# A change to a kernel

A Trainium2 kernel in Tile. Each change is traced through the code before it is run; then its result is given, and at the end why.

## The inputs

The reference program's inputs, by name, type and shape:

~~~text
L0_attn_x: float32 [16, 512, 128]
L0_attn_qkv_w: float32 [384, 128]
L0_attn_qkv_b: float32 [384]
L0_attn_proj_w: float32 [128, 128]
L0_attn_proj_b: float32 [128]
L0_ffn_router_w: float32 [160, 128]
L0_ffn_expert_bias: float32 [160]
L0_ffn_w_gate: float32 [160, 64, 128]
L0_ffn_w_down: float32 [160, 128, 64]
L0_ffn_w_gate_shared: float32 [64, 128]
L0_ffn_w_down_shared: float32 [128, 64]
L0_c: float32 [16, 128]
L0_wmod: float32 [128, 768]
~~~

## The kernel

This version passes the check below. Parts that the changes do not touch are left out, as marked.

~~~python
from contextlib import ExitStack
from collections import deque
from types import SimpleNamespace
import concourse.bass as bass
import concourse.tile as tile
from concourse import mybir
from concourse._compat import with_exitstack
FP = mybir.dt.float32
BF = mybir.dt.bfloat16
I32 = mybir.dt.int32
AF = mybir.ActivationFunctionType
ALU = mybir.AluOpType
AX = mybir.AxisListType
PSUM = bass.MemoryType.PSUM
SA, CA, GA, SB, CB, GB = range(6)
NB = 16
S = 512
D = 128
P = 128
NBLK = S // P
H = 16
HD = 8
HP = 32
GH = P // HP
NG = H // GH
NREP = 4
MROW = 96
VW = 168
E = 160
I = 64
NC = E * I // P
GROUPS = (6, 5, 3, 2)
TOPK = 8
FAR = 1e30
TINY = 1e-30
LAG = 5
PACE, PACE_SLOTS = 1.3, 0.8
AFTER, LATER, AHEAD, SLACK = 0.8, 4.0, 3.0, 3.0
URGENT = 3
EPS = 1e-5
TOPK_EPS = 1e-9
ROUTED = 2.5
SCALE = HD ** -0.5
def slot_blocks(batches):
    return TOPK * NBLK * batches + NC
NKM = slot_blocks(max(GROUPS))
def heads_of(v):
    return v[:, :, 0 : H * (HD + 1)].rearrange("p n (h e) -> p n h e", e=HD + 1)
@with_exitstack
def block_kernel(ctx: ExitStack, tc: tile.TileContext, t: dict, out: bass.AP):
    nc = tc.nc
    PE, SP = mybir.EngineType.PE, mybir.EngineType.SP
    ctx.enter_context(
        tc.manual_schedule(engines={PE, SP, mybir.EngineType.Activation, mybir.EngineType.DVE})
    )
    const = ctx.enter_context(tc.tile_pool(name="const", bufs=1))
    sb = ctx.enter_context(tc.tile_pool(name="sb", bufs=1))
    now = SimpleNamespace(ps=None, pairs=3)
    steps = Steps()
    vec, act = Counted(nc.vector, steps, "vec"), Counted(nc.scalar, steps, "act")
    def load(name, shape, dt=FP, rows=False, pool=const):
        dst = pool.tile(shape, dt, tag=name, name=name)
        nc.sync.dma_start(out=dst, in_=t[name].partition_broadcast(P) if rows else t[name])
        return dst
    def mm(out_, lhsT, rhs, start=True, stop=True, share=1):
        steps.last = nc.tensor.matmul(out_, lhsT=lhsT, rhs=rhs, start=start, stop=stop).ins
        n = 1
        for d in rhs.shape[1:]:
            n *= d
        steps.work(max(n, 64) * (4 if rhs.dtype == FP else 1) / share / 2400)
    def turned(out_, in_, ident):
        steps.last = nc.tensor.transpose(out_, in_, ident).ins
        steps.work(0.11 if in_.dtype == FP else 0.06)
    xs = {}
    def fetch_x(b):
        xs[b] = sb.tile([P, NBLK, D], FP, tag="x", name="x", bufs=5)
        nc.sync.dma_start(out=xs[b], in_=t["x"][b].rearrange("(n p) d -> p n d", p=P))
    fetch_x(0)
    with tc.tile_pool(name="pmod", bufs=1, space=PSUM) as pp, tc.tile_pool(
        name="smod", bufs=1
    ) as sp:
        mod = modulation(nc, t, const, pp, sp)
        wproj = load("wprojT", [D, D])
        bv, bproj = load("bv", [D, 1], pool=sp), load("bproj", [D, 1], pool=sp)
        bias_e = load("bias_e", [1, E], pool=sp)
        gated = const.tile([D, NB], FP, tag="gated", name="gated")
        pb_ = pp.tile([D, 1], FP)
        mm(pb_, wproj, bv)
        nc.vector.tensor_tensor(bproj, pb_, bproj, ALU.add)
        nc.vector.tensor_scalar(gated, mod[:, GA, :], bproj, None, ALU.mult)
        bias3 = const.tile([3, E], BF, tag="bias3", name="bias3")
        three_ = sp.tile([1, 3, E], BF)
# ... lines 93 to 99 left out
    sa = attn.enter_context(tc.tile_pool(name="attn", bufs=1))
    now.ps = attn.enter_context(tc.tile_pool(name="attn_ps", bufs=1, space=PSUM))
    c = SimpleNamespace(
        ident=load("ident", [P, P]),
        wqk=load("wqk", [D, 2, 2, D], pool=sa),
        bqk=load("bqk", [D, 2, 2], pool=sa),
        turn=load("turn", [D, 2, S], pool=sa),
        wv=load("wvT", [D, D], pool=sa),
        identb=load("identb", [P, P], BF),
        mask_q=load("mask_q", [P, 2, P], BF, pool=sa),
# ... lines 110 to 113 left out
    def load_rest():
        c.wrout = load("wroutT", [D, E])
        c.wgs = load("wgsT", [D, I])
        c.wds = load("wdsT", [I, D])
        c.bias_p = load("bias_p", [NC, 2])
        c.ones = load("ones", [P, 1])
        c.earlier = load("earlier", [P, P], BF)
        c.many = load("many", [1, P], BF)
        c.pairs = load("pairs", [NC, 2, NC])
        c.spread = load("spread", [NC, 2, E])
        c.table = load("table", [P, 2, NKM])
    eps = const.tile([P, 1], FP, tag="eps", name="eps")
    nc.vector.memset(eps, EPS)
    minus = const.tile([P, 1], FP, tag="minus", name="minus")
    nc.vector.memset(minus, -1.0)
    zeros = const.tile([P, 2, D], FP, tag="zeros", name="zeros")
    nc.vector.memset(zeros, 0.0)
    def bank2():
        return now.ps.tile([P, 2, S], FP, tag="s", name="s", bufs=now.pairs)
    def bank(shape=None, dt=FP):
        return now.ps.tile(shape or [P, S], dt, tag="o", name="o", bufs=1)
    stat = const.tile([P, 2, NB * NBLK, 2], FP, tag="stat", name="stat")
    def moments(kind, b, blocks):
        for j in blocks:
            six = sb.tile([P, 6], FP, tag="six", name="six", bufs=2)
            vec.bn_stats(six, xs[b][:, j, :])
            vec.bn_aggr(stat[:, kind, b * NBLK + j, :], six)
    def invert(kind, b):
        s = stat[:, kind, b * NBLK : (b + 1) * NBLK, 1]
        act.activation(s, s, AF.Ln, bias=eps)
        act.activation(s, s, AF.Exp, scale=-0.5)
    def offsets(kind, b):
        m = stat[:, kind, b * NBLK : (b + 1) * NBLK, 0]
        s = stat[:, kind, b * NBLK : (b + 1) * NBLK, 1]
        vec.scalar_tensor_tensor(m, m, -1.0, s, ALU.mult, ALU.mult)
    def normalize(y, kind, b):
        for j in range(NBLK):
            n = b * NBLK + j
            act.activation(
                y[:, j, :],
                xs[b][:, j, :],
                AF.Identity,
                bias=stat[:, kind, n, 0:1],
                scale=stat[:, kind, n, 1:2],
            )
    NO_SYNC = mybir.DependencyInfo(mybir.DependencyClass.NoSync, mybir.DependencyReason.DATA)
    SYNC = mybir.DependencyInfo(mybir.DependencyClass.Sync, mybir.DependencyReason.DATA)
    fence = const.tile([1, 8], FP, tag="fence", name="fence")
    behind = []
    def in_order(ins):
        if behind:
            tc.add_manual_dep(ins, behind[-1].name, NO_SYNC, reason="order of issue")
        behind.append(ins)
    def paced():
        mark = nc.gpsimd.memset(fence, 0.0).ins
        if steps.last is not None:
            tc.add_manual_dep(mark, steps.last.name, SYNC, reason="pace")
        in_order(mark)
    def side(op, *args):
        in_order(getattr(nc.gpsimd, op)(*args).ins)
        return LATER
    reps = []
    for i in range(NREP):
        pair = [
            sa.tile([P, GH, S], BF, tag=f"{side_}rep{i}", name=f"{side_}rep{i}") for side_ in "qk"
# ... lines 179 to 184 left out
    vs = [sa.tile([P, NBLK, VW], FP, tag=f"v{i}", name=f"v{i}") for i in range(3)]
# ... lines 186 to 190 left out
    def prepare(b):
# ... lines 192 to 198 left out
        xn = sa.tile([P, NBLK, D], FP, tag="xn", name="xn")
# ... lines 200 to 204 left out
        hT = sa.tile([D, S], FP, tag="hT", name="hT")
# ... lines 206 to 211 left out
    def rotate(b, side_, hT):
        pq = bank2()
        rot = sa.tile([P, 2, S], FP, tag="rot", name="rot", bufs=2)
# ... lines 215 to 228 left out
        three = sa.tile([P, 3, S], BF, tag="three", name="three", bufs=2)
# ... lines 230 to 235 left out
        to = parts[b % 3]
# ... lines 237 to 242 left out
        done[b] = done.get(b, 0) + 1
    def values(b, hT):
        pv = bank2()[:, 0, :].rearrange("p (j d) -> p j d", d=D)
        for j in range(NBLK):
            mm(pv[:, j, :], hT[:, j * P : (j + 1) * P], c.wv)
        act.copy(
            heads_of(vs[b % 3])[:, :, :, 0:HD], pv.rearrange("p j (h d) -> p j h d", d=HD)
        )
        done[b] = done.get(b, 0) + 1
        yield
    def fetch(gg):
        b, g = divmod(gg, NG)
        q, k = (rep[0 : 9 * HD].rearrange("r h t -> r (h t)") for rep in reps[gg % NREP])
        of = parts[b % 3]
        nc.sync.dma_start(out=k, in_=of[1, g].unsqueeze(1).broadcast_to([3 * HD, 3, GH * S]))
        for j in range(3):
            nc.sync.dma_start(out=q[3 * HD * j : 3 * HD * (j + 1)], in_=of[0, g])
# ... lines 260 to 288 left out
    def maxima(gg, heads, spans):
        if gg not in mins:
            mins[gg] = sa.tile([P, NBLK, GH], FP, tag="mins", name="mins", bufs=3)
        s = scores(gg, heads, spans, False)
        for i, c0 in spans:
            vec.tensor_reduce(
                mins[gg][:, i, heads.start : heads.stop],
                s[:, :, c0 : c0 + P * (i + 1)],
                AX.X,
                ALU.max,
                negate=True,
            )
    MAXIMA = (
# ... lines 302 to 307 left out
    def shift(gg):
        m = mins.pop(gg)
        ms = sa.tile([P, NBLK, 3, GH], BF, tag="ms", name="ms", bufs=2)
# ... lines 311 to 318 left out
        mT = sa.tile([3 * GH, S], BF, tag="mT", name="mT", bufs=2)
# ... lines 320 to 323 left out
    WEIGHTS = {0: (0, 0), 3: (1, 0), 1: (1, P), 2: (2, 0)}
    EXPS = (
# ... lines 326 to 331 left out
    pts = [
        sa.tile([P, GH, n], FP, tag=f"pT{i}", name=f"pT{i}") for i, n in enumerate((S, S, 2 * P))
    ]
    def exponentials(gg, heads, spans):
        s = scores(gg, heads, spans, True)
        pT = pts[WEIGHTS[spans[0][0]][0]]
        act.activation(pT[:, heads.start : heads.stop, :], s, AF.Exp, scale=SCALE)
    def weighted(gg, i, av):
        b, g = divmod(gg, NG)
# ... lines 341 to 351 left out
    def collect(g, avs, att):
# ... lines 353 to 356 left out
        rs = sb.tile([P, NBLK, GH], FP, tag="rs", name="rs")
        vec.reciprocal(rs, wide_[:, :, :, HD])
        n = HD * GH
        vec.tensor_tensor(
            att[:, :, g * n : (g + 1) * n].rearrange("p j (h d) -> p j h d", d=HD),
            wide_[:, :, :, 0:HD],
            rs.unsqueeze(3).broadcast_to([P, NBLK, GH, HD]),
            ALU.mult,
        )
    def project(b, att):
# ... lines 367 to 369 left out
        aT = sb.tile([D, S], FP, tag="gT", name="aT")
        act.copy(aT, pt)
        yield
        py = bank2()[:, 0, :]
        mm(py, c.wproj, aT)
        yT = sb.tile([D, S], FP, tag="gT", name="yT")
        act.activation(
            yT, py, AF.Identity, bias=gated[:, b : b + 1], scale=mod[:, GA, b : b + 1]
        )
        yield
        pt = bank2()[:, 0, :]
        for j in range(NBLK):
            turned(pt[:, j * P : (j + 1) * P], yT[:, j * P : (j + 1) * P], c.ident)
        vec.tensor_tensor(xs[b], xs[b], pt.rearrange("p (j d) -> p j d", d=D), ALU.add)
        nc.sync.dma_start(out=rest[b], in_=xs[b])
    rest = [tc.dram_tile([P, NBLK, D], FP, name=f"rest{b}") for b in range(NB)]
    rows = [tc.dram_tile([P, NBLK, D], FP, name=f"rows{b}") for b in range(NB)]
    class Group:
        def __init__(self, g):
            self.g, self.size, self.first = g, GROUPS[g], sum(GROUPS[:g])
            self.tb = NBLK * self.size
            self.nk = slot_blocks(self.size)
            self.nq = self.nk // 4
            self.scale = sb.tile([P, self.tb], FP, tag=f"scale{g}", name="scale")
            self.idx = sb.tile([P, self.tb, TOPK], I32, tag=f"idx{g}", name="idx")
            self.shift = sb.tile([P, self.nk, 2], FP, tag=f"shift{g}", name="shift")
            self.pid = sb.tile([1, self.nq, 9], I32, tag=f"pid{g}", name="pid")
            self.away = sb.tile(
                [P, -(-2 * self.nk // P), P], BF, tag=f"away{g}", name="away"
            )
            self.m, self.before = [], []
            self.xg = tc.dram_tile([self.nk * P, D], FP, name=f"xg{g}")
            self.yg = tc.dram_tile([self.nk * P, D], FP, name=f"yg{g}")
        def clear(self, k):
            view = self.xg.rearrange("(p n) d -> p n d", p=P)[:, k : k + 4, :]
            nc.sync.dma_start(
                out=view.rearrange("p (a n) d -> p a n d", a=2),
                in_=zeros.unsqueeze(1).broadcast_to([P, 2, 2, D]),
            )
    def route(gr, i):
        b = gr.first + i
        for j in range(0, NBLK, 2):
            moments(1, b, (j, j + 1))
            yield
# ... lines 414 to 417 left out
        row = sb.tile([P, 2, D], FP, tag="row", name="row")
        act.copy(row, pr)
        yield
        offsets(1, b)
        yield
        h = sb.tile([P, NBLK, D], FP, tag="h", name="h")
        normalize(h, 1, b)
        xs.pop(b)
        yield
        full = [P, NBLK, D]
        side("tensor_tensor", h, h, row[:, 1:2, :].broadcast_to(full), ALU.mult)
        yield side("tensor_tensor", h, h, row[:, 0:1, :].broadcast_to(full), ALU.add) + 1.5
        nc.sync.dma_start(out=rows[b], in_=h)
# ... lines 431 to 433 left out
        hT = sb.tile([D, S], FP, tag="hT2", name="hT2")
        act.copy(hT, pt)
        yield
        pl = bank2()[:, :, 0 : 2 * E]
        for j in range(NBLK):
            to = pl[:, j // 2, j % 2 * E : (j % 2 + 1) * E]
            mm(to, hT[:, j * P : (j + 1) * P], c.wrout, j % 2 == 0, False)
            mm(to, c.onesb[0:3, :], bias3, False, j % 2 == 1)
        key = sb.tile([P, NBLK, E], FP, tag="prob", name="prob")
        act.activation(
            key.rearrange("p (a j) e -> p a (j e)", a=2), pl, AF.Exp, scale=-1.0
        )
        act.activation(key, key, AF.Identity, bias=minus, scale=-1.0)
        yield
        top = sb.tile([P, NBLK, TOPK], FP, tag="top", name="top")
        for j in range(NBLK):
            vec.max(top[:, j, :], key[:, j, :])
            vec.match_replace(
                out=key[:, j, :], in_to_replace=top[:, j, :], in_values=key[:, j, :], imm_value=1.0
# ... lines 453 to 455 left out
        m = sb.tile([P, NBLK, E], BF, tag="m", name="m", bufs=max(GROUPS) + 2)
# ... lines 457 to 459 left out
        before = sb.tile([P, E], BF, tag="before", name="before", bufs=max(GROUPS) + 3)
        if i == 0:
            vec.memset(before, 0.0)
            gr.before.append(before)
            before = sb.tile([P, E], BF, tag="before", name="before", bufs=max(GROUPS) + 3)
        two = sb.tile([P, 2, E], BF, tag="two", name="two")
# ... lines 466 to 470 left out
        rs = gr.scale[:, i * NBLK : (i + 1) * NBLK]
        vec.reciprocal(top, top)
        vec.tensor_reduce(rs, top, AX.X, ALU.add, negate=True)
        vec.tensor_scalar(rs, rs, TOPK_EPS, None, ALU.add)
        vec.reciprocal(rs, rs)
        vec.tensor_scalar(rs, rs, ROUTED, None, ALU.mult)
    def place(gr):
        tmp = lambda shape, dt, tag: sb.tile(shape, dt, tag=tag, name=tag)
        nk = gr.nk
        pc = bank([NC, 2])
        for a in range(2):
            mm(
# ... lines 483 to 485 left out
            )
        num = tmp([NC, 6], FP, "num")
        whole = tmp([NC, 1], I32, "whole")
        vec.tensor_copy(num[:, 0:1], pc[:, 0:1])
        vec.tensor_tensor(num[:, 1:2], num[:, 0:1], pc[:, 1:2], ALU.add)
        vec.tensor_scalar(whole, num[:, 1:2], float(P - 1), None, ALU.add)
        vec.tensor_scalar(whole, whole, 7, None, ALU.arith_shift_right)
        vec.tensor_scalar(num[:, 2:3], whole, 1.0, None, ALU.max)
        blocks, slots = c.table[:, 0, :nk], c.table[:, 1, :nk]
        yield "o"
        pe = bank([NC, 2])
        for a in range(2):
            mm(pe[:, a : a + 1], c.pairs[:, a, :], num[:, 2:3])
        edge = tmp([NC, 2], FP, "edge")
        vec.tensor_copy(edge, pe)
        vec.tensor_scalar(num[:, 3:4], edge[:, 0:1], float(P), None, ALU.mult)
        vec.tensor_tensor(num[:, 4:5], num[:, 0:1], num[:, 3:4], ALU.add)
        vec.tensor_tensor(num[:, 5:6], num[:, 1:2], num[:, 3:4], ALU.add)
        yield "o"
        pb = bank([1, E])
        for n, col in enumerate((3, 0)):
            mm(pb, num[:, col : col + 1], c.spread[:, n, :], n == 0, n == 1)
        first = tmp([1, 2, E], I32, "first")
        digits = tmp([1, 2, E], BF, "digits")
        vec.tensor_scalar(first[:, 0, :], pb, 1.0, None, ALU.add)
# ... lines 511 to 513 left out
        yield "o"
        pair = tmp([NC, 2, NKM], FP, "of")
        ended, of = pair[:, 0, :nk], pair[:, 1, :nk]
        vec.tensor_scalar(ended, blocks[:NC, :], edge[:, 1:2], None, ALU.is_ge)
        vec.tensor_scalar(of, blocks[:NC, :], edge[:, 0:1], None, ALU.is_ge)
        vec.tensor_tensor(of, of, ended, ALU.subtract)
        yield "o"
        pp_ = bank([1, nk])
        mm(pp_, c.ones[:NC, :], ended)
        pid = gr.pid[:, : gr.nq, :]
        four = pp_.rearrange("o (q j) -> o q j", j=4)
        vec.tensor_scalar(pid[:, :, 1:5], four, float(NC - 1), None, ALU.min)
        vec.tensor_scalar(pid[:, :, 0:1], four[:, :, 0:1], float(NC - 4), None, ALU.min)
        vec.tensor_tensor(
            pid[:, :, 5:9],
            pid[:, :, 1:5],
            pid[:, :, 0:1].broadcast_to([1, gr.nq, 4]),
            ALU.subtract,
        )
        yield
        for i in range(gr.size):
            m = gr.m[i]
            eight = tmp([P, NBLK, TOPK], FP, "eight")
            key = tmp([P, NBLK, E], FP, "key")
            pk = bank2()[:, :, 0 : 2 * E]
            for j in range(NBLK):
# ... lines 540 to 542 left out
                for n, (w, r) in enumerate(terms):
                    to = pk[:, j // 2, j % 2 * E : (j % 2 + 1) * E]
                    mm(to, w, r, j % 2 == 0 and n == 0, j % 2 == 1 and n == len(terms) - 1)
            vec.tensor_tensor(
                key.rearrange("p (a j) e -> p a (j e)", a=2),
                pk,
                m.rearrange("p (a j) e -> p a (j e)", a=2),
                ALU.mult,
            )
            yield
            for j in range(NBLK):
                vec.max(eight[:, j, :], key[:, j, :])
            yield
            at = gr.idx[:, NBLK * i : NBLK * (i + 1), :]
            low = tmp([P, 2, NBLK, TOPK], I32, "low")
            vec.tensor_scalar(at, eight, 1.0, None, ALU.subtract)
            vec.tensor_scalar(low[:, 0], at, P - 1, 2, ALU.bitwise_and, ALU.logical_shift_left)
# ... lines 560 to 565 left out
        yield "o"
        lim = gr.shift[:, :nk, :]
        for a in range(2):
            pl = bank([P, nk])
            mm(pl, num[:, 4 + a : 5 + a].broadcast_to([NC, P]), of)
            vec.tensor_tensor(lim[:, :, a], pl, slots, ALU.is_gt)
            yield "o"
        vec.tensor_tensor(lim[:, :, 1], lim[:, :, 1], lim[:, :, 0], ALU.subtract)
        vec.tensor_scalar(lim, lim, 1.0, FAR, ALU.subtract, ALU.mult)
        flat = tmp([P, 2 * NKM], BF, "flat")[:, : 2 * nk]
        vec.tensor_copy(flat, lim.rearrange("p n a -> p (n a)"))
        yield "o"
        pa = bank([P, -(-2 * NKM // P) * P], BF)
        for n, c0 in enumerate(range(0, 2 * nk, P)):
            k = min(P, 2 * nk - c0)
            turned(pa[:k, n * P : (n + 1) * P], flat[:, c0 : c0 + k], c.identb)
            vec.tensor_copy(gr.away[:k, n, :], pa[:k, n * P : (n + 1) * P])
        yield "o"
        for a in range(2):
            pl = bank([P, nk])
            mm(pl, c.bias_p[:, a : a + 1].broadcast_to([NC, P]), of)
            vec.tensor_tensor(lim[:, :, a], pl, lim[:, :, a], ALU.add)
            yield "o"
    scatters = deque()
    next_rows = deque()
    def look_ahead():
        if scatters:
            gr, i = scatters.popleft()
            h = sb.tile([P, NBLK, D], FP, tag="hs", name="hs", bufs=2)
            nc.sync.dma_start(out=h, in_=rows[gr.first + i])
            next_rows.append((gr, i, h))
    def scattering():
        while True:
            while not next_rows:
                look_ahead()
                yield None
            gr, i, h = next_rows.popleft()
            look_ahead()
            for j in range(NBLK):
                for k in range(TOPK):
                    paced()
                    s = nc.gpsimd.indirect_dma_start(
                        out=gr.xg,
                        out_offset=bass.IndirectOffsetOnAxis(
                            ap=gr.idx[:, NBLK * i + j, k : k + 1], axis=0
# ... lines 611 to 616 left out
                    in_order(s)
                    left[gr.g] -= 1
                    yield s
    left = [GROUPS[g] * NBLK * TOPK for g in range(len(GROUPS))]
    moe = SimpleNamespace(sb=None)
    class Quad:
        def __init__(self, gr, q):
            self.gr, self.q = gr, q
            self.rows = slice(4 * q * P, 4 * (q + 1) * P)
        def numbers(self, engine, at, n, top):
            return nc.values_load_multi_w_load_instructions(
                self.gr.pid[0:1, self.q, at : at + n],
                engines=[engine],
                min_val=0,
                max_val=top,
                skip_runtime_bounds_check_because="it counts pairs, and is clipped",
            )[1]
        def load(self):
            self.xs = moe.sb.tile([P, 4, D], FP, tag="xs", name="xs", bufs=4)
            nc.sync.dma_start(
                out=self.xs, in_=self.gr.xg[self.rows, :].rearrange("(p n) d -> p n d", n=4)
            )
        def load_down(self):
            (p0,) = self.numbers(SP, 0, 1, NC - 4)
            self.wd = moe.sb.tile([P, 4, D], FP, tag="wd", name="wd", bufs=5)
            nc.sync.dma_start(out=self.wd, in_=t["wdT"][:, bass.ds(p0, 4), :])
        def turn(self):
            pt = now.ps.tile([P, S], FP, tag="turn", name="turn")
            for j in range(4):
                turned(pt[:, j * P : (j + 1) * P], self.xs[:, j, :], c.ident)
            self.xT = moe.sb.tile([P, S], FP, tag="xT", name="xT", bufs=3)
            act.copy(self.xT, pt)
        def name_up(self):
            self.pids = self.numbers(PE, 1, 4, NC - 1)
        def up(self):
            pu = bank2().rearrange("p a (j n) -> p (a j) n", j=2)
            for j in range(4):
                mm(
                    pu[:, j, 0 : P + 2],
                    self.xT[:, j * P : (j + 1) * P],
                    wg[:, bass.ds(self.pids[j], 1), :].rearrange("p o n -> p (o n)"),
                    j % 2 == 0,
                    False,
                )
                n, k = divmod(4 * self.q + j, P // 2)
                rows_ = min(P, 2 * self.gr.nk - n * P)
                mm(
                    pu[:, j, 0:P].rearrange("p (a i) -> p a i", a=2),
                    self.gr.away[:rows_, n, :],
                    c.identb[:rows_, 2 * k : 2 * k + 2].unsqueeze(2).broadcast_to([rows_, 2, I]),
                    False,
                    j % 2 == 1,
                )
            if self.q % 2 == 0:
                self.z = moe.sb.tile([P, 2, 4, 2], FP, tag="z", name="z", bufs=3)
            else:
                self.z = self.other.z
            vec.tensor_tensor(
                self.z[:, self.q % 2],
                pu[:, :, P : P + 2],
                self.gr.shift[:, 4 * self.q : 4 * self.q + 4, :],
                ALU.add,
            )
            self.u = moe.sb.tile([P, 4, P], FP, tag="su", name="su", bufs=3)
            act.activation(self.u, pu[:, :, 0:P], AF.Silu)
        def begin_weights(self):
            if self.q % 2 == 0:
                return
            z = moe.sb.tile([P, 2, 4], FP, tag="z1", name="z1", bufs=3)
            self.w = moe.sb.tile([P, 2, 4], FP, tag="w", name="w", bufs=4)
            self.other.w = self.w
            self.s = moe.sb.tile([P, 2, 4], FP, tag="sz", name="sz", bufs=3)
            vec.tensor_tensor(z, self.z[:, :, :, 0], self.z[:, :, :, 1], ALU.max)
            vec.tensor_scalar(self.w, z, 0.0, TINY, ALU.is_equal, ALU.mult)
            vec.tensor_tensor(z, z, self.w, ALU.add)
            vec.reciprocal(self.w, z)
            act.activation(self.s, z, AF.Silu)
        def end_weights(self):
            if self.q % 2:
                vec.tensor_tensor(self.w, self.w, self.s, ALU.mult)
        def back(self):
            pt = now.ps.tile([P, S], FP, tag="back", name="back")
            for j in range(4):
                turned(pt[:, j * P : (j + 1) * P], self.u[:, j, :], c.ident)
            self.hT = moe.sb.tile([P, S], FP, tag="hwT", name="hwT", bufs=3)
            vec.tensor_copy(self.hT, pt)
        def name_down(self):
            self.at = self.numbers(PE, 5, 4, 3)
        def down(self):
            py = now.ps.tile([P, S], FP, tag="down", name="down")
            for j in range(4):
                mm(
                    py[:, j * D : (j + 1) * D],
                    self.hT[:, j * P : (j + 1) * P],
                    self.wd[:, bass.ds(self.at[j], 1), :].rearrange("p o n -> p (o n)"),
                )
            y = moe.sb.tile([P, 4, D], FP, tag="y", name="y", bufs=3)
            vec.tensor_tensor(
                y,
                py.rearrange("p (n d) -> p n d", d=D),
                self.w[:, self.q % 2].unsqueeze(2).broadcast_to([P, 4, D]),
                ALU.mult,
            )
            nc.sync.dma_start(
                out=self.gr.yg[self.rows, :].rearrange("(p n) d -> p n d", n=4), in_=y
            )
    residual = {}
    def shared_expert(b):
        xr = moe.sb.tile([P, NBLK, D], FP, tag="xr", name="xr", bufs=4)
        nc.sync.dma_start(out=xr, in_=rest[b])
        h = moe.sb.tile([P, NBLK, D], FP, tag="hr", name="hr")
        nc.sync.dma_start(out=h, in_=rows[b])
        yield "o"
        pg = bank([P, D])
        mm(pg, mod[:, GB, b : b + 1].broadcast_to([D, P]), c.ident)
        gate = moe.sb.tile([P, D], FP, tag="gate", name="gate", bufs=4)
        act.copy(gate, pg)
        yield "o"
        pt = bank()
        for j in range(NBLK):
            turned(pt[:, j * P : (j + 1) * P], h[:, j, :], c.ident)
        hT = moe.sb.tile([D, S], FP, tag="hrT", name="hrT")
        act.copy(hT, pt)
        wdg = moe.sb.tile([I, D], FP, tag="wdg", name="wdg")
        vec.tensor_tensor(wdg, c.wds, gate[0:I, :], ALU.mult)
        yield "o"
        ph = bank()[:I, :]
        mm(ph, c.wgs, hT)
        us = moe.sb.tile([I, S], FP, tag="us", name="us")
        act.activation(us, ph, AF.Silu)
        yield "o"
        py = bank([P, NBLK, D])
        for j in range(NBLK):
            mm(py[:, j, :], us[:, j * P : (j + 1) * P], wdg)
        vec.tensor_tensor(xr, xr, py, ALU.add)
        residual[b] = xr, gate
    gathers, sums = deque(), deque()
    def gathering():
        while True:
            while not gathers:
                yield None
            gr, i, j = gathers.popleft()
            got = moe.sb.tile([P, TOPK, D], FP, tag="got", name="got", bufs=LAG + 2)
            for k in range(TOPK):
                paced()
                s = nc.gpsimd.indirect_dma_start(
                    out=got[:, k, :],
                    out_offset=None,
                    in_=gr.yg,
                    in_offset=bass.IndirectOffsetOnAxis(
                        ap=gr.idx[:, NBLK * i + j, k : k + 1], axis=0
                    ),
                ).ins
                in_order(s)
                yield s
            sums.append((gr, i, j, got))
    def combine(gr, i, j, got):
# ... lines 774 to 777 left out
        vec.scalar_tensor_tensor(
# ... lines 779 to 781 left out
            gate,
            ALU.mult,
            ALU.mult,
        )
        vec.tensor_tensor(xr[:, j, :], xr[:, j, :], got[:, 2, :], ALU.add)
        if j == NBLK - 1:
            nc.sync.dma_start(out=out[b].rearrange("(n p) d -> p n d", p=P), in_=xr)
    NGG = NB * NG
    groups = [Group(g) for g in range(len(GROUPS))]
    clears = deque((gr, k) for gr in groups for k in range(0, gr.nk, 4))
    wg = const.tile([D, NC, P + 2], FP, tag="wg", name="wg")
    placed, atts, collected = set(), {}, set()
    def stream(*sources):
        return next((s for s in map(next, sources) if s is not None), None)
    scatter = scattering()
    class Pacer:
        def __init__(self, pace, *sources):
            self.pace, self.sources, self.due = pace, sources, steps.now
        def __call__(self):
            while steps.now >= self.due:
                self.due = max(self.due, steps.now - 4 * self.pace) + self.pace
                if stream(*self.sources) is None:
                    break
    def collecting(gg, avs):
        b, g = divmod(gg, NG)
        if g == 0:
            atts[b] = sb.tile([P, NBLK, D], FP, tag="att", name="att")
        collect(g, avs, atts[b])
        collected.add(gg)
        if g == NG - 1:
            steps.add(2, projecting(b), AFTER)
        yield
    def projecting(b):
        yield from project(b, atts.pop(b))
        (gr,) = (gr for gr in groups if gr.first <= b < gr.first + gr.size)
        steps.add(4, routing(gr, b - gr.first), AFTER)
    def routing(gr, i):
        yield from route(gr, i)
        if i == gr.size - 1:
            steps.add(5, placing(gr), AFTER, "o")
    def placing(gr):
        while gr.g and gr.g - 1 not in placed:
            yield "o"
        yield from place(gr)
        placed.add(gr.g)
    def need(there):
        while not there():
            if not steps.tick():
                steps.skip()
    class Behind:
        gg = av = None
    behind_ = Behind()
    def late(i):
        gg, av = behind_.gg, behind_.av
        if gg is None:
            return
        weighted(gg, i, av)
        if i == 2:
            need(lambda: gg == 0 or gg - 1 in collected)
            avs = sb.tile([P, S], FP, tag="avs", name="avs")
            act.copy(avs, av)
            steps.add(1, collecting(gg, avs), steps.behind() + AFTER, "o")
    def attend(gg, pacer):
        def e(n):
            return lambda: exponentials(gg, *EXPS[n])
        def m(n):
            return lambda: gg + 2 < NGG and maxima(gg + 2, *MAXIMA[n])
        def shift_next():
            if gg + 2 < NGG:
                steps.add(0, shift(gg + 2), steps.behind())
        def w(i):
            return lambda: late(i)
        def first():
            behind_.gg, behind_.av = gg, now.ps.tile([P, S], FP, tag="av", name="av")
            weighted(gg, 0, behind_.av)
        order = (m(0), e(0), m(1), e(1), w(1), m(2), w(3), e(2), m(3), w(2), m(4), e(3), e(4), first)
        need(lambda: gg in shifted)
        for n, item in enumerate(order):
            item()
            if n == 10:
                shift_next()
            if n % 4 == 1 and clears:
                gr, k = clears.popleft()
                gr.clear(k)
            steps.tick()
            pacer()
        if gg + NREP < NGG:
            need(lambda: done.get((gg + NREP) // NG) == 3)
            fetch(gg + NREP)
    nc.scalar.preload_act_table_set("natural_log_exp_and_others")
# ... lines 872 to 874 left out
    steps.add(3, prepare(0))
    need(lambda: done.get(0) == 3)
    fetch(0)
    fetch(1)
    steps.add(3, prepare(1))
    for gg in range(2):
# ... lines 881 to 884 left out
        if gg == 0:
            fetch(2)
            fetch(3)
    need(lambda: done.get(1) == 3)
    pacer = Pacer(PACE, scatter)
    for gg in range(NGG):
        b, g = divmod(gg, NG)
        if g == 0 and b + 2 < NB:
            steps.add(3, prepare(b + 2))
        if g == 2 and b + 3 < NB:
            need(lambda: b < 2 or b - 2 not in xs)
            fetch_x(b + 3)
        attend(gg, pacer)
        k = (gg - 41) // 2
        if gg % 2 and 0 <= k < 8:
            sl = slice(k * NC // 8, (k + 1) * NC // 8)
            nc.sync.dma_start(out=wg[:, sl, :], in_=t["wgT"][:, sl, :])
    for i in (1, 3, 2):
        late(i)
        steps.tick()
    attn.close()
    moe.sb = ctx.enter_context(tc.tile_pool(name="moe", bufs=1))
    now.ps = ctx.enter_context(tc.tile_pool(name="moe_ps", bufs=1, space=PSUM))
    now.pairs = 2
    gather = gathering()
    pacer = Pacer(PACE_SLOTS, scatter, gather)
    quads = [Quad(gr, q) for gr in groups for q in range(gr.nq)]
    for even, odd in zip(quads[::2], quads[1::2]):
        even.other, odd.other = odd, even
    shares = deque((gr.first + i) for gr in groups for i in range(gr.size))
    shared_last, gathered_last = None, -1
    def prepare_sums():
        nonlocal shared_last, gathered_last
        if gathers:
            gathered_last = gathers[0][0].first + gathers[0][1]
        if shares and shares[0] <= gathered_last + 1 and (
            shared_last is None or shared_last in residual
        ):
            shared_last = shares.popleft()
            steps.add(1, shared_expert(shared_last))
    def add_up(most):
        while len(sums) > most:
            b = sums[0][0].first + sums[0][1]
            while b not in residual:
                prepare_sums()
                if not steps.tick():
                    steps.skip()
            combine(*sums.popleft())
    for i in range(-3, len(quads) + 7):
        for stage, q in (
            ("load", i + 3),
            ("load_down", i - 3),
            ("name_up", i - 1),
            ("name_down", i - 5),
            ("end_weights", i - 4),
            ("begin_weights", i - 3),
            ("turn", i),
            ("up", i - 2),
            ("back", i - 4),
            ("down", i - 6),
        ):
            if not 0 <= q < len(quads):
                continue
            quad = quads[q]
            if stage == "load" and quad.q == 0:
                need(lambda: quad.gr.g in placed)
                while left[quad.gr.g]:
                    stream(scatter)
            getattr(quad, stage)()
            if stage == "down" and quad.q == quad.gr.nq - 1:
                gathers.extend((quad.gr, k, j) for k in range(quad.gr.size) for j in range(NBLK))
        prepare_sums()
        steps.tick()
        pacer()
        add_up(LAG)
    while stream(gather) is not None:
        steps.tick()
        add_up(2)
        prepare_sums()
    add_up(0)
class Counted:
    def __init__(self, engine, steps, name):
        self.engine, self.steps, self.name = engine, steps, name
        self.rate, self.fixed = (960, 0.15) if name == "vec" else (1200, 0.22)
    def __getattr__(self, op):
        def call(*args, **kwargs):
            n = 1
            for a in (*args, *kwargs.values()):
                k = 1
                for d in getattr(a, "shape", ())[1:]:
                    k *= d
                n = max(n, k)
            us = n / self.rate * (6 if op == "reciprocal" else 1) + self.fixed
            self.steps.follow(self.name, us)
            return getattr(self.engine, op)(*args, **kwargs)
        return call
class Steps:
    def __init__(self):
        self.now = self.free = 0.0
        self.ends = {"vec": 0.0, "act": 0.0}
        self.all, self.last = [], None
    def work(self, us):
        self.now = max(self.now + us, *(e - AHEAD for e in self.ends.values()))
    def follow(self, name, us):
        self.ends[name] = max(self.ends[name], self.now + 0.3) + us
    def behind(self):
        return max(0.0, max(self.ends.values()) - self.now)
    def add(self, rank, steps, delay=0.0, kind=None):
        self.all.append([rank, self.now + delay, kind, steps])
        self.all.sort(key=lambda s: s[0])
    def tick(self, most=2):
        ran = 0
        for s in list(self.all):
            if ran == most:
                break
            if s[1] > self.now or (s[2] == "o" and self.free > self.now):
                continue
            if s[0] > URGENT and self.behind() > SLACK and self.now - s[1] < 2 * AHEAD:
                continue
            what = next(s[3], self)
            after = self.now + self.behind()
            if s[2] == "o":
                self.free = after + 0.3
            if what is self:
                self.all.remove(s)
            else:
                s[1] = after + (what if isinstance(what, float) else AFTER)
                s[2] = what if what == "o" else None
            ran += 1
        return ran
    def skip(self):
        self.now = max(
            self.now + 0.1, min(max(s[1], self.free if s[2] else 0.0) for s in self.all)
        )
def modulation(nc, t, const, pp, sp):
    cT = sp.tile([D, NB], FP, name="cT")
    wmod = sp.tile([D, 6 * D], FP, name="wmod")
    nc.sync.dma_start(out=cT, in_=t["cT"])
    nc.sync.dma_start(out=wmod, in_=t["wmod"])
    mod = const.tile([D, 6, NB], FP, tag="mod", name="mod")
    sc = sp.tile([D, NB], FP)
    nc.scalar.activation(sc, cT, AF.Silu)
    pm = pp.tile([D, 6, NB], FP)
# ... lines 1028 to 1034 left out
    for k in (GA, GB):
        g = mod[:, k, :]
        sign = sp.tile([D, NB], FP)
        nc.vector.tensor_scalar(sign, g, 0.0, 2.0, ALU.is_ge, ALU.mult)
        nc.vector.tensor_scalar(sign, sign, 1.0, None, ALU.subtract)
        mag = sp.tile([D, NB], FP)
# ... lines 1041 to 1045 left out
_OUT = (NB, S, D)
def _dims():
    import numpy as np
    return np.tile(np.repeat(np.arange(HD), GH), NG)
def _constants():
# ... lines 1051 to 1059 left out
    turn = np.stack(
        [
            np.concatenate([cos, cos])[_dims()],
            np.concatenate([-sin, sin])[_dims()],
        ],
        1,
    )
    above = np.triu(np.ones((P, P), np.float32), k=1) * np.float32(-1e30)
    pair, expert = np.arange(NC), np.arange(E)
    slot, block = np.arange(P), np.arange(NKM)
    return {
# ... lines 1071 to 1081 left out
        "table": np.stack(
            [np.tile(block, (P, 1)), slot[:, None] + P * block[None, :]], 1
# ... lines 1084 to 1089 left out
def kernel(**inputs):
# ... lines 1091 to 1125 left out
    for name, v in arrays.items():
        v = np.ascontiguousarray(v)
        given[f"in_{name}"] = v
        aps[name] = nc.dram_tensor(
            f"in_{name}", v.shape, mybir.dt.from_np(v.dtype), kind="ExternalInput"
        ).ap()
    out = nc.dram_tensor("out", _OUT, FP, kind="ExternalOutput").ap()
# ... lines 1133 to 1137 left out
~~~

## The check

Each version is built for the chip and then run in the instruction-level simulator with its race detector on. The run must end, and the outputs must be finite and agree with the reference within bounds. A version can fail by a data race, a semaphore race, a deadlock, NaN or inf, wrong values, a read of memory that it has not written, or a refusal by the build. The simulator fills memory that was never written with NaN and refuses most reads of bytes that still belong to an earlier tile. Tile gives a tile its slot at its first write; tiles of one tag take their slots in the order in which the code first writes them, while other ready work may be reordered; a deadlock over slots is found when the kernel is built.

## Change 1, to the kernel above

~~~diff
--- before.py
+++ after.py
@@ -33,7 +33,7 @@
 TOPK = 8
 FAR = 1e30
 TINY = 1e-30
-LAG = 5
+LAG = 4
 PACE, PACE_SLOTS = 1.3, 0.8
 AFTER, LATER, AHEAD, SLACK = 0.8, 4.0, 3.0, 3.0
 URGENT = 3
@@ -44,6 +44,8 @@
 def slot_blocks(batches):
     return TOPK * NBLK * batches + NC
 NKM = slot_blocks(max(GROUPS))
+def spare(batches):
+    return 8 if batches > 1 else 6
 def heads_of(v):
     return v[:, :, 0 : H * (HD + 1)].rearrange("p n (h e) -> p n h e", e=HD + 1)
 @with_exitstack
@@ -384,6 +386,7 @@
         nc.sync.dma_start(out=rest[b], in_=xs[b])
     rest = [tc.dram_tile([P, NBLK, D], FP, name=f"rest{b}") for b in range(NB)]
     rows = [tc.dram_tile([P, NBLK, D], FP, name=f"rows{b}") for b in range(NB)]
+    somes = const.tile([1, len(GROUPS)], I32, tag="somes", name="somes")
     class Group:
         def __init__(self, g):
             self.g, self.size, self.first = g, GROUPS[g], sum(GROUPS[:g])
@@ -394,6 +397,7 @@
             self.idx = sb.tile([P, self.tb, TOPK], I32, tag=f"idx{g}", name="idx")
             self.shift = sb.tile([P, self.nk, 2], FP, tag=f"shift{g}", name="shift")
             self.pid = sb.tile([1, self.nq, 9], I32, tag=f"pid{g}", name="pid")
+            self.some = somes[:, g : g + 1]
             self.away = sb.tile(
                 [P, -(-2 * self.nk // P), P], BF, tag=f"away{g}", name="away"
             )
@@ -522,6 +526,8 @@
         mm(pp_, c.ones[:NC, :], ended)
         pid = gr.pid[:, : gr.nq, :]
         four = pp_.rearrange("o (q j) -> o q j", j=4)
+        n0 = nk - 4 * spare(gr.size)
+        vec.tensor_scalar(gr.some, pp_[:, n0 : n0 + 1], float(NC), None, ALU.is_lt)
         vec.tensor_scalar(pid[:, :, 1:5], four, float(NC - 1), None, ALU.min)
         vec.tensor_scalar(pid[:, :, 0:1], four[:, :, 0:1], float(NC - 4), None, ALU.min)
         vec.tensor_tensor(
@@ -623,6 +629,7 @@
         def __init__(self, gr, q):
             self.gr, self.q = gr, q
             self.rows = slice(4 * q * P, 4 * (q + 1) * P)
+            self.alone = False
         def numbers(self, engine, at, n, top):
             return nc.values_load_multi_w_load_instructions(
                 self.gr.pid[0:1, self.q, at : at + n],
@@ -631,20 +638,25 @@
                 max_val=top,
                 skip_runtime_bounds_check_because="it counts pairs, and is clipped",
             )[1]
+        ALONE = {"xs": "a", "xT": "b", "su": "a", "wd": "c", "hwT": "b", "y": "a"}
+        def tile(self, shape, tag, bufs):
+            if self.alone:
+                return moe.sb.tile(shape, FP, tag=self.ALONE[tag], name=tag)
+            return moe.sb.tile(shape, FP, tag=tag, name=tag, bufs=bufs)
         def load(self):
-            self.xs = moe.sb.tile([P, 4, D], FP, tag="xs", name="xs", bufs=4)
+            self.xs = self.tile([P, 4, D], "xs", 4)
             nc.sync.dma_start(
                 out=self.xs, in_=self.gr.xg[self.rows, :].rearrange("(p n) d -> p n d", n=4)
             )
         def load_down(self):
             (p0,) = self.numbers(SP, 0, 1, NC - 4)
-            self.wd = moe.sb.tile([P, 4, D], FP, tag="wd", name="wd", bufs=5)
+            self.wd = self.tile([P, 4, D], "wd", 5)
             nc.sync.dma_start(out=self.wd, in_=t["wdT"][:, bass.ds(p0, 4), :])
         def turn(self):
             pt = now.ps.tile([P, S], FP, tag="turn", name="turn")
             for j in range(4):
                 turned(pt[:, j * P : (j + 1) * P], self.xs[:, j, :], c.ident)
-            self.xT = moe.sb.tile([P, S], FP, tag="xT", name="xT", bufs=3)
+            self.xT = self.tile([P, S], "xT", 3)
             act.copy(self.xT, pt)
         def name_up(self):
             self.pids = self.numbers(PE, 1, 4, NC - 1)
@@ -667,7 +679,7 @@
                     False,
                     j % 2 == 1,
                 )
-            if self.q % 2 == 0:
+            if self.alone or self.q % 2 == 0:
                 self.z = moe.sb.tile([P, 2, 4, 2], FP, tag="z", name="z", bufs=3)
             else:
                 self.z = self.other.z
@@ -677,28 +689,32 @@
                 self.gr.shift[:, 4 * self.q : 4 * self.q + 4, :],
                 ALU.add,
             )
-            self.u = moe.sb.tile([P, 4, P], FP, tag="su", name="su", bufs=3)
+            self.u = self.tile([P, 4, P], "su", 3)
             act.activation(self.u, pu[:, :, 0:P], AF.Silu)
         def begin_weights(self):
-            if self.q % 2 == 0:
+            if self.q % 2 == 0 and not self.alone:
                 return
+            of = slice(self.q % 2, self.q % 2 + 1) if self.alone else slice(0, 2)
             z = moe.sb.tile([P, 2, 4], FP, tag="z1", name="z1", bufs=3)
             self.w = moe.sb.tile([P, 2, 4], FP, tag="w", name="w", bufs=4)
-            self.other.w = self.w
+            if not self.alone:
+                self.other.w = self.w
             self.s = moe.sb.tile([P, 2, 4], FP, tag="sz", name="sz", bufs=3)
-            vec.tensor_tensor(z, self.z[:, :, :, 0], self.z[:, :, :, 1], ALU.max)
-            vec.tensor_scalar(self.w, z, 0.0, TINY, ALU.is_equal, ALU.mult)
-            vec.tensor_tensor(z, z, self.w, ALU.add)
-            vec.reciprocal(self.w, z)
-            act.activation(self.s, z, AF.Silu)
+            z, w = z[:, of], self.w[:, of]
+            vec.tensor_tensor(z, self.z[:, of, :, 0], self.z[:, of, :, 1], ALU.max)
+            vec.tensor_scalar(w, z, 0.0, TINY, ALU.is_equal, ALU.mult)
+            vec.tensor_tensor(z, z, w, ALU.add)
+            vec.reciprocal(w, z)
+            act.activation(self.s[:, of], z, AF.Silu)
         def end_weights(self):
-            if self.q % 2:
-                vec.tensor_tensor(self.w, self.w, self.s, ALU.mult)
+            if self.q % 2 or self.alone:
+                of = slice(self.q % 2, self.q % 2 + 1) if self.alone else slice(0, 2)
+                vec.tensor_tensor(self.w[:, of], self.w[:, of], self.s[:, of], ALU.mult)
         def back(self):
             pt = now.ps.tile([P, S], FP, tag="back", name="back")
             for j in range(4):
                 turned(pt[:, j * P : (j + 1) * P], self.u[:, j, :], c.ident)
-            self.hT = moe.sb.tile([P, S], FP, tag="hwT", name="hwT", bufs=3)
+            self.hT = self.tile([P, S], "hwT", 3)
             vec.tensor_copy(self.hT, pt)
         def name_down(self):
             self.at = self.numbers(PE, 5, 4, 3)
@@ -710,7 +726,7 @@
                     self.hT[:, j * P : (j + 1) * P],
                     self.wd[:, bass.ds(self.at[j], 1), :].rearrange("p o n -> p (o n)"),
                 )
-            y = moe.sb.tile([P, 4, D], FP, tag="y", name="y", bufs=3)
+            y = self.tile([P, 4, D], "y", 2)
             vec.tensor_tensor(
                 y,
                 py.rearrange("p (n d) -> p n d", d=D),
@@ -720,6 +736,21 @@
             nc.sync.dma_start(
                 out=self.gr.yg[self.rows, :].rearrange("(p n) d -> p n d", n=4), in_=y
             )
+    def spare_quads(gr):
+        some = nc.values_load_multi_w_load_instructions(
+            gr.some, min_val=0, max_val=1,
+            skip_runtime_bounds_check_because="it is the result of a comparison",
+        )[1][0]
+        with tc.If(some != 0):
+            for q in range(gr.nq - spare(gr.size), gr.nq):
+                quad = Quad(gr, q)
+                quad.alone = True
+                for stage in ("load", "load_down", "turn", "name_up", "up", "name_down"):
+                    getattr(quad, stage)()
+                quad.begin_weights()
+                quad.end_weights()
+                quad.back()
+                quad.down()
     residual = {}
     def shared_expert(b):
         xr = moe.sb.tile([P, NBLK, D], FP, tag="xr", name="xr", bufs=4)
@@ -908,7 +939,7 @@
     now.pairs = 2
     gather = gathering()
     pacer = Pacer(PACE_SLOTS, scatter, gather)
-    quads = [Quad(gr, q) for gr in groups for q in range(gr.nq)]
+    quads = [Quad(gr, q) for gr in groups for q in range(gr.nq - spare(gr.size))]
     for even, odd in zip(quads[::2], quads[1::2]):
         even.other, odd.other = odd, even
     shares = deque((gr.first + i) for gr in groups for i in range(gr.size))
@@ -951,7 +982,8 @@
                 while left[quad.gr.g]:
                     stream(scatter)
             getattr(quad, stage)()
-            if stage == "down" and quad.q == quad.gr.nq - 1:
+            if stage == "down" and quad.q == quad.gr.nq - spare(quad.gr.size) - 1:
+                spare_quads(quad.gr)
                 gathers.extend((quad.gr, k, j) for k in range(quad.gr.size) for j in range(NBLK))
         prepare_sums()
         steps.tick()
~~~

### Trace

1. Hunks in order.
 - `LAG` 5 to 4: `got` has `bufs=LAG + 2`, so 7 to 6 slots, and `add_up(LAG)` changes.
 - `spare(batches)` is new.
 - `somes`, a const tile [1,4] I32, with `gr.some` as one column of it.
 - `place` writes `gr.some` from `pp_` (PSUM tag "o").
 - `Quad.alone`, `ALONE` and `Quad.tile`: tags a, b, c in the moe pool, one slot each.
 - `up`, `begin_weights` and `end_weights` gain a one-quad form on tags z, z1, w, sz.
 - `y` drops from 3 slots to 2.
 - `spare_quads`: register load, `tc.If`, 8 quads.
 - `quads` is shortened, and the trigger for gathers moves.

2. Counts. NC = 160*64/128 = 80. `slot_blocks` gives nk = 272, 240, 176, 144 and nq = 68, 60, 44, 36. All sizes exceed 1, so `spare` is 8 everywhere and the value 6 is never used. The main list holds 60, 52, 36, 28 quads per group, all even. `zip(quads[::2], quads[1::2])` still pairs q=0 with q=1 inside each group. Last main quads are q = 59, 51, 35, 27, matching `quad.gr.nq - spare(quad.gr.size) - 1`.

3. Is the flag right? `n0 = nk - 4 * spare(gr.size)` is 240 for group 0. The first spare quad is q=60, whose rows start at block 240. `mm(pp_, c.ones[:NC, :], ended)` counts the pairs whose end is at or below the block. If the count is 80, no pair owns block 240 or a later one. If it is below 80, `is_lt` writes 1. A block owned exactly at 240 makes its pair unended, so the flag is 1. There is no off-by-one. For group 3, n0 = 112 and q = 28, also equal.

4. Operand legality and the producer of `gr.some`. VectorE reads one PSUM tensor and writes I32 to SBUF, the same form as `pid[:, :, 1:5]`. Each group writes its column in `place`. `need(lambda: quad.gr.g in placed)` runs at that group's q=0, before `spare_quads`. The four columns are disjoint, so one group's flag is not overwritten by another's.

5. What does a skipped branch leave unwritten? The tail of `gr.yg`, for group 0 blocks 240 to 271. Gathers read rows at `gr.idx`, which address slots of pairs with assigned rows. By step 3 none lies in the tail when the flag is 0. Part of the index arithmetic is left out in `place`, but the change does not touch it. Nothing else consumes `yg`. The tail of `xg` is still cleared by the `clears` deque over the full nk.

6. Order inside one spare quad, on single-slot tags.
 - a: `xs` is written by DMA and read by `turn`; `su` is written in `up` and read by `back`; `y` is written in `down` and read by the store.
 - b: `xT` is written in `turn` and read in `up`; `hwT` is written in `back` and read in `down`.
 - c: `wd` is written in `load_down` and read in `down`.
 Each tile's last reader is written before the next tile's first write. For q=61, `xs` waits for the store of q=60's `y`, already issued on SP. No cycle appears. All tiles are 2048 bytes per partition, so sharing changes no slot size.

7. Could tiles held across the If exhaust its slots? Take L as the last main quad (odd) and i = L+6, after `down(L)`.
 - z: `up` has run through L+4, `begin_weights` through L+3. L+3 has even q and returned at once. The pair L+3/L+4 holds one of 3 slots.
 - w: the pair L+1/L+2 holds one of 4.
 - sz: `end_weights(L+2)` ran in this iteration before the If, so none is held.
 - z1: consumed in its own call.
 - PSUM `turn`, `back`, `down` and `s`: each is evacuated in the method that fills it.
 The If can obtain every slot from readers before it. For the last group no later quad exists.

8. The one-quad weight form. For q=61, `of` is 1:2. `up` writes `self.z[:, 1]`; `begin_weights` reads `self.z[:, of, :, 0]`, shape [P,1,4], equal to z and w after slicing. `self.s[:, of]` is written, `end_weights` multiplies that half, and `down` reads `self.w[:, 1]`. For q=60 the index is 0 throughout. The unwritten half is never read. `self.other` is skipped by `self.alone` in both places. The main path has `of = slice(0, 2)`, which is the old full operation.

9. Numbers in the spare quads. `name_up` precedes `up`, and `name_down` precedes `down`. `pid` covers all `gr.nq` quads, so q=67 is written. The method called `tile` lives in class scope, and the later methods reach it as `self.tile`; the module name is not hidden from them.

10. Space. Removed: one `got` slot, 8*128*4 = 4096 bytes, and one `y` slot, 2048. Added: a, b, c, 3*2048 = 6144. The moe pool's change is 0 bytes. `somes` adds 16 bytes, padded to 32, in `const`. The full totals cannot be formed, since several allocations are in left-out lines. PSUM in the moe phase: s takes 2*2 banks, o, turn, back and down one each, giving 8, unchanged.

11. Does `got` with 6 slots deadlock? After `add_up(4)`, at most 4 sums wait and one tile is being filled. Does the If's extra `steps.now` let the pacer run far? `max(self.due, steps.now - 4 * self.pace) + self.pace` limits catch-up to about 5 calls, while a tile takes 8. So at most one append occurs: 5 waiting plus one new is 6. `add_up` then retires in order. The fit is exact. The tail loop drains to 2.

12. Control flow among the engines. The flag is loaded with no `engines` argument, apparently on every engine, GpSimd included. The body has no GpSimd instruction. `paced()` after the If can name `steps.last`, a matmul inside the body, with a SYNC edge. Would a skipped body leave that wait unmet? The same crossing exists for data: gathers depend on `yg` stores inside the body. A conditional is scheduled as one unit and the framework generates its semaphores, so a dependency leaving the body has to be met on both paths. No printed line shows a manual edge treated differently. The `behind` edge also crosses the block, pointing backwards in program order. The Trainium skill does not say how a builder resolves these. This remains the main uncertainty.

13. Order of gathers. `spare_quads(quad.gr)` is called before `gathers.extend`, so every write to `yg` is traced ahead of its first gather. The scatters into that `xg` were all traced by the end of the group's q=0 load, where `while left[quad.gr.g]` traces those still left. Reads of `xg` in the body follow them.

14. Weighing. No certain fault appears: the flag matches the skipped blocks, slots are obtainable, and shapes agree. The riskiest new access is the gather from a `yg` whose tail may be unwritten, closed by `n0 = nk - 4 * spare(gr.size)` with `is_lt` against NC. What remains is the manual edge into the conditional (a deadlock or refusal) and the 32 bytes in `const`. The forecast is a pass.

Verdict before the run: it passes the check (chance of passing: 75 in 100).

### Result

The version deadlocked.

~~~text
DeadlockException: Deadlock detected!
Tile z_17499 (needed by I-17466, BassTileConditionalBlock from kernel.py::744) is waiting for a slot of tag 'z' (without tag= or offset=, a tile's tag is its name) of pool 'moe' (bufs=3); only 1 of that tag's slots is held (by z_17357), but this control-flow block can't start until as many are free as its body uses.
If the tiles on a line above must be live at the same time, raise bufs= for their tag or give some of them another tag.
  line 1165, in kernel: with tile.TileContext(nc) as tc:
~~~

## Trying a fix

The message says the conditional block cannot start until as many `z` slots are free as its body uses; `bufs=3`, one is held by `z_17357`. `spare_quads` builds eight quads, and `if self.alone or self.q % 2 == 0:` makes each take a `z`, so the body claims all three. At i = L+6, `up(L+3)` has written a main `z` that `begin_weights(L+4)` reads only after the block: neither can go first. `w` has the same slip: the body's eight tiles cycle over four slots while the pair L+1/L+2 holds one until a later `down`. The repair tried here keeps body tiles off tags held across the block. `z1` and `sz` have no such holder. Raising `bufs` could merely let the body claim more, so `ALONE` is the place.

~~~diff
--- before.py
+++ after.py
@@ -639,5 +639,7 @@
                 skip_runtime_bounds_check_because="it counts pairs, and is clipped",
             )[1]
-        ALONE = {"xs": "a", "xT": "b", "su": "a", "wd": "c", "hwT": "b", "y": "a"}
+        ALONE = {
+            "xs": "a", "xT": "b", "su": "a", "wd": "c", "hwT": "b", "y": "a", "z": "b", "w": "d"
+        }
         def tile(self, shape, tag, bufs):
             if self.alone:
@@ -681,5 +683,5 @@
                 )
             if self.alone or self.q % 2 == 0:
-                self.z = moe.sb.tile([P, 2, 4, 2], FP, tag="z", name="z", bufs=3)
+                self.z = self.tile([P, 2, 4, 2], "z", 3)
             else:
                 self.z = self.other.z
@@ -697,5 +699,5 @@
             of = slice(self.q % 2, self.q % 2 + 1) if self.alone else slice(0, 2)
             z = moe.sb.tile([P, 2, 4], FP, tag="z1", name="z1", bufs=3)
-            self.w = moe.sb.tile([P, 2, 4], FP, tag="w", name="w", bufs=4)
+            self.w = self.tile([P, 2, 4], "w", 3)
             if not self.alone:
                 self.other.w = self.w
~~~

The body no longer takes `z` or `w` slots. On `b` the order is `xT`, `z`, `hwT`, each read before the next is written. Tag `d` costs 32 bytes, repaid by cutting main `w` from four slots to three, where at most two tiles overlap. The remaining risks are another tag held across the block, the manual edges leaving it, and the space total that left-out lines hide. A pass is more likely than not. Chance of passing: 77 in 100.

The patched version passed the check.

The run confirms that the build and the check pass with `z` and `w` of the body on other tags; the patched version was not run on a chip. It cures the fault for the check and keeps the whole conditional. The `w` move and its cut to three slots had no run of their own. Main `w` loses one spare slot. By the same rule a tag of its own should serve `z` as well as `b`. Nothing printed shows whether the check's inputs take the body of the conditional. The held `z` exists only after groups 0, 1 and 2.

## Why change 1 failed

A control-flow block starts only when as many slots of a tag are free as its body uses; the message gives this rule. A main tile whose last reader is traced behind the block must not share a tag whose slots the body uses up. Before the change no conditional stood in the pipeline: a main tile waited for one slot at a time, and the readers of the earlier tiles came first.

On a chip. The build stops while the instructions are being ordered, so no program exists and nothing reaches a chip.

The trace in hindsight. Step 7 went wrong. It found the right held tiles, "The pair L+3/L+4 holds one of 3 slots" and for w "one of 4", then closed with "The If can obtain every slot from readers before it". Free slots that the body could reuse quad after quad are not enough. The step never counted the body's own use, nor asked where the held z is last read, which the printed stage table answers. Step 12 did state that a conditional is scheduled as one unit, but applied this only to semaphores. Step 14's "slots are obtainable" repeats the error.

The edge suspected in step 12, from `steps.last` inside the body, also stands in the patched version, which passed the check.

To carry over. When work is moved into a `tc.If` in the middle of a software pipeline, count per tag the slots that the whole body uses plus those held by tiles whose last reader comes after the block. If the sum, with a tile that falls under both counted once, exceeds `bufs` and the order of the engines is fixed, as here by `manual_schedule`, the build deadlocks. Give the body tags of its own, raise `bufs` until the sum fits, or put the block where no such tile is held.
